# A change to a kernel

A Trainium2 kernel in raw Bass. Each change is traced through the code before it is run; then its result is given, and at the end why.

## The inputs

From the reference program:

~~~python
kernel_name = 'mk_conv_preact_d4_conv_nchw16_r4_77368a'
~~~

The reference program's inputs, by name, type and shape:

~~~text
x: float32 [8, 16, 128, 128]
L0_conv_w_experts: float32 [3, 16, 16, 3, 3]
L0_conv_bias: float32 [16]
L0_conv_fc_w: float32 [3, 16]
L0_conv_fc_b: float32 [3]
L1_conv_weight: float32 [16, 1, 3, 3]
L3_conv_w1: float32 [64, 128]
L3_conv_w2: float32 [64, 64]
L3_conv_w3: float32 [64, 64]
L3_conv_w4: float32 [64, 64]
L3_conv_w5: float32 [64, 64]
~~~

## The kernel

This version passes the check below. Parts that the changes do not touch are left out, as marked.

~~~python
from contextlib import ExitStack
import numpy as np
import concourse.bass as bass
from concourse import mybir
F32 = mybir.dt.float32
F32R = mybir.dt.float32r
ALU = mybir.AluOpType
ACT = mybir.ActivationFunctionType
AX = mybir.AxisListType
B, C, H, W = 8, 16, 128, 128
R = 8
K = H // R
P = R * C
N = K * W
Q = 4
KB = K // Q
CH = KB * W
EXPERTS = 3
HID = 64
M = P // 32
BOX = 17
RAD = BOX // 2
PITCH = W + BOX
EPS = 1e-5
WIN = 2 * R * C // 4
ORDER = (0, 2, 1, 3)
LAYERS = 4
CONSTS = {}
# ... lines 29 to 48 left out
        at, cols = 0, []
# ... lines 50 to 57 left out
def build(nc, x, w_experts, conv_bias, fc_w, fc_b, w_depth, w1, w2, w3, w4, w5, con_early, con_channel, con_late, out):
    with ExitStack() as ctx:
        def sb(name, shape, dtype=F32):
            return ctx.enter_context(nc.sbuf_tensor(name, shape, dtype))
        def pb(name, shape):
            return ctx.enter_context(nc.psum_tensor(name, shape, F32))
        def sem(name):
            return ctx.enter_context(nc.semaphore(name))
        def const(name, rows=None):
            table, at, n = CONSTS[name]
            return tables[table][0:rows or tables[table].shape[0], at:at + n]
        xs = sb("xs", [P, B * N])
        y0 = sb("y0", [P, K, W + 2])
# ... lines 71 to 85 left out
        NAT = 4 * P
        CHANNEL = con_channel.shape[1]
        LATE = con_late.shape[1]
# ... lines 89 to 103 left out
        fcT = sb("fcT", [C, EXPERTS])
        fcb = sb("fcb", [P, EXPERTS])
# ... lines 106 to 110 left out
        gs = [stat[:, k, 2:5] for k in range(4)]
        nv = [stat[:, k, 5:7] for k in range(4)]
        st = [stat[:, k, 7:9] for k in range(4)]
        pooled = sb("pooled", [C, 1])
        fcp = sb("fcp", [C, EXPERTS])
# ... lines 116 to 124 left out
        s_channel = sem("s_channel")
        s_late = sem("s_late")
        s_weights = sem("s_weights")
        x_loaded = sem("x_loaded")
        zeroed = sem("zeroed")
        setup_dve = sem("setup_dve")
        setup_pe = sem("setup_pe")
        setup_pool = sem("setup_pool")
        stat_step = [sem(f"stat_step{k}") for k in range(4)]
        sums_mm = [sem(f"sums_mm{k}") for k in range(4)]
        norm_step = [sem(f"norm_step{k}") for k in range(4)]
        y0_written = sem("y0_written")
        y1_written = sem("y1_written")
        y2_written = sem("y2_written")
        y3_written = sem("y3_written")
        y3_edges = sem("y3_edges")
        y2_scaled = sem("y2_scaled")
        box_rows = sem("box_rows")
        near_pairs_done = sem("near_pairs_done")
        near_pairs_first = sem("near_pairs_first")
        near_rows = sem("near_rows")
        matrices = sem("matrices")
        win0_in = sem("win0_in")
        win1_in = sem("win1_in")
        stack_in = [sem(f"stack_in{h}") for h in range(2)]
        conv_mm = [sem(f"conv_mm{k}") for k in range(3)]
        conv_evac = [sem(f"conv_evac{k}") for k in range(3)]
        route_step = sem("route_step")
        logits_mm = sem("logits_mm")
        route_exp = sem("route_exp")
# ... lines 155 to 166 left out
        ov = out.rearrange("b c (k r) w -> b r c k w", r=R)
        def sample(i, j=None):
            if j is None:
                return xs[:, bass.ds(i * N, N)]
            return xs[:, bass.ds(i * N + j * CH, CH)]
        def blocks(t, j):
            return t[:, j * KB:(j + 1) * KB, :]
        def rows2(c):
            return y2[:, BOX:BOX + K * PITCH].rearrange("p (k w) -> p k w", w=PITCH)[:, c * KB:(c + 1) * KB, 0:W]
        def own_rows(t, c):
            return t[:, 1 + c * KB:1 + (c + 1) * KB, :]
        STAT = Q + 5
        NORM = 2
        ROUTE = 6
        MIX = 5
        SPREAD = 5
        WIN0 = 14 * 16
        WIN1 = 12 * 16
        LOAD = 16
        STACK = 14 * 16
        Y0 = 8
        def zn(j, q, l, m):
            return j * (Q * LAYERS * M) + (q * LAYERS + l) * M + m + 1
        def clips(j, q):
            return (1, 3) if isinstance(j, int) and (j == B - 1 or j == B - 2 and q == 0) else ()
        def carried(j, q):
            return isinstance(j, int) and j == B - 1 and q < Q - 1
        def steps(j, q, l, m, counted):
            n = sum(LAYERS * len(counted(i, p)) for i in range(j + 1) for p in range(Q) if (i, p) < (j, q))
            c = counted(j, q)
            return n + l * len(c) + c.index(m) + 1
        def clip_n(j, q, l, m):
            return steps(j, q, l, m, clips)
        def relu_n(j, q, l, m):
            if not isinstance(j, int):
                return zn(j, q, l, m)
            return steps(j, q, l, m, lambda i, p: [a for a in range(M) if a not in clips(i, p)])
        def elus(l):
            return g_last if l == LAYERS - 1 else g
        def pair_banks(i, k, n):
            return pz[:, 2:4, :] if isinstance(i, int) and (i, k, n) in ((0, 0, 1), (0, 1, 1), (1, 0, 1)) else pc
        def chunk_bank(i, c):
            if isinstance(i, int) and i == 0:
                return pz[:, c, :] if c < 2 else pc[:, c - 2, :]
            return pc[:, c % 2, :]
        def loaded(i):
            return LOAD if isinstance(i, int) and i == 0 else LOAD * (i + 2)
        def has(i):
            return not isinstance(i, int) or 0 <= i < B
        def part_before(t, p):
            if p:
                return t - 1, p - 1
            return None if isinstance(t, int) and t == 1 else (t - 2, Q - 1)
        def rounds(eng, one):
            one(1)
            with eng.Fori(2, B - 3) as t:
                one(t)
            for t in range(B - 3, B + 1):
                one(t)
        def spread(eng, i):
            eng.wait_ge(mix_step, i * MIX + MIX)
            if not (isinstance(i, int) and i == 0):
                eng.wait_ge(conv_mm[0], 2 * i)
            mixed = wmix[:, 0, :].rearrange("p (o a b) -> p a b o", a=3, b=3)
            mask = const("tap_mask").rearrange("p (a r) -> p a r", a=3)
            for kh in range(3):
                part = tpart[:, kh - 1, :, :] if kh else t0[:, :, :]
                eng.tensor_tensor(
                    part.rearrange("p b (r o) -> p b r o", o=C),
                    mixed[:, kh, :, :].unsqueeze(2).to_broadcast([P, 3, 2, C]),
                    mask[:, kh, :].unsqueeze(1).unsqueeze(3).to_broadcast([P, 3, 2, C]), ALU.mult).then_inc(spread_step, 1)
            eng.wait_ge(spread_step, i * SPREAD + 2)
            eng.tensor_tensor(t0[:, :, :], t0[:, :, :], tpart[:, 0, :, :], ALU.add).then_inc(spread_step, 1)
            eng.wait_ge(spread_step, i * SPREAD + 4)
            eng.tensor_tensor(t0[:, :, :], t0[:, :, :], tpart[:, 1, :, :], ALU.add).then_inc(spread_step, 1)
        def around(y, win, h, last):
            a, b = h * WIN, WIN - h * WIN
            lo, hi = h * K // 2, (h + 1) * K // 2
            first, end = max(lo, 1), min(hi, K - 1)
            if last:
                return [(win[1][b + 3 * C:b + 4 * C, lo:end], y[0:C, lo + 1:end + 1])]
            return [(win[0][b:b + WIN, lo:hi], y[C:5 * C, lo:hi]),
                    (win[1][a:a + WIN, lo:hi], y[3 * C:7 * C, lo:hi]),
                    (win[0][a + C:a + WIN, lo:hi], y[0:3 * C, lo:hi]),
                    (win[0][a:a + C, first:hi], y[7 * C:P, first - 1:hi - 1]),
                    (win[1][b:b + 3 * C, lo:hi], y[5 * C:P, lo:hi])]
        def windows0(eng, i, halves, last):
            for h in halves:
                eng.wait_ge(y0_written, Y0 * i + Y0 // 2 * (h + 1))
                for dst, rows in around(y0, win0, h, False):
                    eng.dma_start(dst, rows).then_inc(win0_in, 16)
                dst, rows = ((win0[1][3 * C:4 * C, K - 1:K], y0[6 * C:7 * C, K - 1:K]) if h else
                             (win0[0][0:C, 0:1], y0[C:2 * C, 0:1]))
                eng.dma_start(dst, rows).then_inc(win0_in, 16)
            if last:
                eng.wait_ge(y0_written, Y0 * i + Y0)
                for h in range(2):
                    for dst, rows in around(y0, win0, h, True):
                        eng.dma_start(dst, rows).then_inc(win0_in, 16)
        def windows1(eng, i, halves, last):
            for h in halves:
                eng.wait_ge(y1_written, 2 * i + h + 1)
                for dst, rows in around(y1, win1, h, False):
                    eng.dma_start(dst, rows).then_inc(win1_in, 16)
            if last:
                eng.wait_ge(y1_written, 2 * i + 2)
                for h in range(2):
                    for dst, rows in around(y1, win1, h, True):
                        eng.dma_start(dst, rows).then_inc(win1_in, 16)
        def stacks(eng, i, h):
            eng.wait_ge(near_rows, Q * i + 2 * h + 2)
            if not (isinstance(i, int) and i == 0):
                eng.nop(nofuse=True)
                eng.wait_ge(z_mm, zn(i - 1, 2 * h + 1, 0, M - 1))
                eng.nop(nofuse=True)
            lo, hi = h * K // 2, (h + 1) * K // 2
            up, down = max(lo, 1), max(lo - 1, 0)
            for m in range(M):
                a, b = max(2 * m - 1, 0), min(2 * m + 3, R)
                top, bottom = C * (a - 2 * m + 1), C * (b - 2 * m)
                eng.dma_start(stack[m][top:3 * C, lo:hi], near_sum[C * a:C * (2 * m + 2), lo:hi]).then_inc(stack_in[h], 16)
                eng.dma_start(stack[m][3 * C:5 * C, lo:hi], y3[2 * C * m:2 * C * m + 2 * C, lo:hi, 1:W + 1]).then_inc(stack_in[h], 16)
                eng.dma_start(stack[m][5 * C:5 * C + bottom, lo:hi], near_sum[2 * C * m:C * b, lo:hi]).then_inc(stack_in[h], 16)
            eng.dma_start(stack[0][0:C, up:hi], near_sum[7 * C:P, up - 1:hi - 1]).then_inc(stack_in[h], 16)
            eng.dma_start(stack[3][7 * C:P, down:hi - 1], near_sum[0:C, down + 1:hi]).then_inc(stack_in[h], 16)
        block = ctx.enter_context(nc.Block())
        @block.sync
        def _(sp):
            def load(i):
                sp.dma_start(xs[:, bass.ds(i * N, N)].rearrange("p (k w) -> p k w", w=W), xv[i]).then_inc(x_loaded, 16)
            def load_rows(i, first, end):
                sp.dma_start(xs[first * C:end * C, i * N:(i + 1) * N].rearrange("p (k w) -> p k w", w=W),
                             xv[i][first:end]).then_inc(x_loaded, 16)
            load(0)
            sp.dma_start(tables[0], con_early).then_inc(s_early, 16)
            def store(j):
                sp.wait_ge(out_evac, Q * j + Q)
                sp.dma_start(ov[j] if isinstance(j, int) else ov[bass.ds(j, 1)].rearrange("b r c k w -> (b r) c k w"),
                             xs[:, bass.ds(j * N, N)].rearrange("p (k w) -> p k w", w=W)).then_inc(out_stored, 16)
            def one(t):
                if has(t - 2):
                    store(t - 2)
                if has(t + 1):
                    sp.wait_ge(conv_mm[1], 2 * (t + 1))
                    sp.nop(nofuse=True)
                    windows1(sp, t + 1, range(2), True)
                first = isinstance(t, int) and t == 1
                if first:
                    sp.wait_ge(x_loaded, loaded(4))
                    load(5)
                if has(t + 2):
                    sp.wait_ge(conv_mm[0], 2 * (t + 2))
                    sp.nop(nofuse=True)
                    windows0(sp, t + 2, range(2), True)
                if has(t):
                    stacks(sp, t, 0)
                    stacks(sp, t, 1)
                if first:
                    sp.wait_ge(x_loaded, loaded(5))
                    load(6)
                    sp.wait_ge(x_loaded, loaded(6))
                    load(7)
            sp.wait_ge(x_loaded, LOAD)
            sp.dma_start(tables[2], con_late).then_inc(s_late, 16)
            load_rows(1, 0, R // 2)
            sp.wait_ge(zeroed, N_ZEROED)
            windows0(sp, 0, (0,), True)
            load_rows(1, R // 2, R)
            sp.wait_ge(x_loaded, LOAD * 3)
            load(2)
            windows1(sp, 0, (0,), True)
            sp.wait_ge(conv_mm[0], 2)
            windows0(sp, 1, (0,), True)
            sp.wait_ge(x_loaded, loaded(2))
            load(3)
            sp.wait_ge(conv_mm[0], 4)
# ... lines 343 to 345 left out
            stacks(sp, 0, 0)
            sp.wait_ge(x_loaded, loaded(3))
            load(4)
            rounds(sp, one)
# ... lines 350 to 352 left out
        def _(pool):
            pool.memset(wnat[:, :, :], 0.0).then_inc(zeroed, 1)
            pool.memset(w5T[:, :], 0.0).then_inc(zeroed, 1)
            pool.memset(win1[0][:, 0, :], 0.0).then_inc(zeroed, 1)
            pool.memset(win1[1][:, K - 1, :], 0.0).then_inc(zeroed, 1)
            for at in (0, W + 1):
                pool.memset(y1[:, :, at:at + 1], 0.0).then_inc(zeroed, 1)
            pool.memset(y2[:, :], 0.0).then_inc(zeroed, 1)
            pool.memset(box_sum[:, 0, :], 0.0).then_inc(zeroed, 1)
            pool.memset(box_sum[:, K + 1, :], 0.0).then_inc(zeroed, 1)
            pool.memset(stack[0][:, 0, :], 0.0).then_inc(zeroed, 1)
            pool.memset(stack[3][:, K - 1, :], 0.0).then_inc(zeroed, 1)
            pool.wait_ge(zeroed, N_ZEROED)
            pool.wait_ge(s_early, 16)
            def scales(i, k):
                pool.wait_ge(stat_step[k], i * STAT + STAT)
                if k < 2 and not (isinstance(i, int) and i == 0):
                    pool.wait_ge((y0_written, y1_written)[k], (Y0, 2)[k] * i)
                pool.tensor_tensor(st[k][:, 0:1], nv[k][:, 1:2], const("neg_half"), ALU.pow).then_inc(norm_step[k], 1)
                pool.wait_ge(norm_step[k], i * NORM + 1)
                pool.nop(nofuse=True)
                pool.tensor_scalar(st[k][:, 1:2], gs[k][:, 0:1], st[k][:, 0:1], -1.0, ALU.mult, ALU.mult).then_inc(norm_step[k], 1)
            def mix(i):
                n = MIX * i
                src = [wc[:, e, :, :].rearrange("p o t -> p (o t)") for e in range(EXPERTS)]
                pool.wait_ge(route_step, i * ROUTE + ROUTE)
                pool.nop(nofuse=True)
                pool.tensor_scalar(wmix[:, 0, :], src[0], route[:, 0:1], None, ALU.mult).then_inc(mix_step, 1)
                for e in range(1, EXPERTS):
                    if e > 1:
                        pool.wait_ge(mix_step, n + 2 * e - 1)
                        pool.nop(nofuse=True)
                    pool.tensor_scalar(wmix[:, 1, :], src[e], route[:, e:e + 1], None, ALU.mult).then_inc(mix_step, 1)
                    pool.wait_ge(mix_step, n + 2 * e)
                    pool.tensor_tensor(wmix[:, 0, :], wmix[:, 0, :], wmix[:, 1, :], ALU.add).then_inc(mix_step, 1)
            def normal2(i, c):
                if c == 0:
                    pool.wait_ge(norm_step[2], i * NORM + NORM)
                    pool.wait_ge(box_rows, Q * i)
                rows = rows2(c)
                one, two = (st[2][:, n:n + 1].unsqueeze(2).to_broadcast([P, KB, W]) for n in range(2))
                pool.tensor_tensor(rows, sample(i, c).rearrange("p (k w) -> p k w", w=W), one, ALU.mult).then_inc(y2_scaled, 1)
                pool.wait_ge(y2_scaled, Q * i + c + 1 - Q)
                pool.tensor_tensor(rows, rows, two, ALU.add).then_inc(y2_written, 1)
            def edges3(i):
                pool.wait_ge(conv_mm[2], Q * i + Q)
                pool.nop(nofuse=True)
                for at in (0, W + 1):
                    pool.memset(y3[:, :, at:at + 1], 0.0).then_inc(y3_edges, 1)
            def near_sums(i, c):
                if c == 0:
                    for h in range(2):
                        pool.wait_ge(stack_in[h], STACK * i)
                pool.wait_ge(y3_edges, 2 * i + 2)
                pool.wait_ge(y3_written, 2 * i + c // 2 + 1)
                y, o = blocks(y3, c), blocks(near_sum, c)
                pool.tensor_tensor(o, y[:, :, 0:W], y[:, :, 1:W + 1], ALU.add).then_inc(near_pairs_done, 1)
                pool.wait_ge(near_pairs_done, Q * i + c - 1)
                if isinstance(i, int) and i == 0 and c == 2:
                    pool.wait_ge(near_rows, 2)
                pool.tensor_tensor(o, o, y[:, :, 2:W + 2], ALU.add).then_inc(near_rows, 1)
            def one(t):
                if has(t + 1):
                    scales(t + 1, 1)
                if has(t + 2):
                    mix(t + 2)
                    spread(pool, t + 2)
                if has(t):
                    edges3(t)
                    scales(t, 3)
                    for c in range(Q):
                        near_sums(t, c)
                if has(t + 3):
                    scales(t + 3, 0)
                if has(t + 1):
                    scales(t + 1, 2)
                    for c in range(Q):
                        normal2(t + 1, c)
            scales(0, 0)
            mix(0)
            spread(pool, 0)
            scales(0, 1)
            scales(1, 0)
            mix(1)
            spread(pool, 1)
            scales(2, 0)
            scales(0, 2)
            scales(1, 1)
            edges3(0)
            scales(0, 3)
            for c in range(2, Q):
                near_sums(0, c)
            mix(2)
            spread(pool, 2)
            scales(3, 0)
            scales(1, 2)
            for c in range(Q):
                normal2(1, c)
            rounds(pool, one)
        @block.scalar
        def _(act):
            act.dma_start(tables[1], con_channel).then_inc(s_channel, 16)
            with nc.allow_non_contiguous_dma(reason="small weights, once"):
                act.dma_start(wc_in[:, :, :], w_experts.rearrange("n o c a b -> c (n o) (a b)")).then_inc(s_channel, 16)
                act.dma_start(wd_in[:, :], w_depth.rearrange("c z a b -> c (z a b)")).then_inc(s_channel, 16)
                act.dma_start(bias_in[:, :], conv_bias.rearrange("(c z) -> c z", z=1)).then_inc(s_channel, 16)
                act.dma_start(fcT[:, :], fc_w.rearrange("n c -> c n")).then_inc(s_channel, 16)
            act.dma_start(fcb_in[:, :], fc_b.rearrange("(z n) -> z n", z=1)).then_inc(s_channel, 16)
            for p in range(2):
                act.dma_start(w1raw[p * HID:(p + 1) * HID, :], w1).then_inc(s_weights, 16)
                act.dma_start(w5raw[:, p, :], w5).then_inc(s_weights, 16)
            act.wait_ge(zeroed, 1)
            for p in range(2):
                for l, w in enumerate((w2, w3, w4)):
                    act.dma_start(wnat[p * HID:(p + 1) * HID, 1 + l, p * HID:(p + 1) * HID], w).then_inc(s_weights, 16)
            def normal0(i, c):
                if c == 0:
                    act.wait_ge(norm_step[0], i * NORM + NORM)
                    if not (isinstance(i, int) and i == 0):
                        act.wait_ge(win0_in, WIN0 * i)
                act.activation(blocks(y0, c)[:, :, 1:W + 1], sample(i, c).rearrange("p (k w) -> p k w", w=W), ACT.Identity,
                               bias=st[0][:, 1:2], scale=st[0][:, 0:1]).then_inc(y0_written, 1)
                if c % 2:
                    rows = slice((c - 1) * KB, (c + 1) * KB)
                    act.wait_ge(y0_written, Y0 * i + 2 * c)
                    act.copy(y0[:, rows, 0:1], y0[:, rows, 2:3]).then_inc(y0_written, 1)
                    act.copy(y0[:, rows, W + 1:W + 2], y0[:, rows, W - 1:W]).then_inc(y0_written, 1)
            def normal1(i, half):
                if half == 0:
                    act.wait_ge(norm_step[1], i * NORM + NORM)
                    if not (isinstance(i, int) and i == 0):
                        act.wait_ge(win1_in, WIN1 * i)
                rows = slice(half * K // 2, (half + 1) * K // 2)
                act.activation(y1[:, rows, 1:W + 1], sample(i).rearrange("p (k w) -> p k w", w=W)[:, rows, :], ACT.Abs,
                               bias=st[1][:, 1:2], scale=st[1][:, 0:1]).then_inc(y1_written, 1)
            def softmax_exp(i):
                act.wait_ge(route_step, i * ROUTE + 4)
                act.activation(ex[:, 0:EXPERTS], logit[:, :], ACT.Exp, bias=nmax[:, 0:1],
                               accum_out=ex[:, EXPERTS:EXPERTS + 1]).then_inc(route_exp, 1)
            def elu(j, q, l):
                def relu(m):
                    act.wait_ge(z_mm, zn(j, q, l, m))
                    act.activation(u[:, m, :], pz[:, m, :], ACT.Relu, scale=-1.0, bias=0.0).then_inc(relu_done, 1)
                def exp(m):
                    if m in clips(j, q):
                        act.wait_ge(clip_done, clip_n(j, q, l, m))
                        act.activation(u[:, m, :], u[:, m, :], ACT.Exp).then_inc(exp_done, 1)
                    else:
                        act.wait_ge(relu_done, relu_n(j, q, l, m))
                        act.activation(u[:, m, :], u[:, m, :], ACT.Exp, scale=-1.0).then_inc(exp_done, 1)
# ... lines 503 to 515 left out
            def one(t):
                first = isinstance(t, int) and t == 1
                for p in range(4):
                    for l in range(LAYERS):
                        at = 4 * p + l
                        elu(t - 1, p, l)
                        if has(t + 1):
                            if at - first in (4, 5):
                                normal1(t + 1, at - first - 4)
                        if has(t + 2):
                            if at == 5 + first:
                                softmax_exp(t + 2)
                            if at in (6, 7, 8, 9):
                                normal0(t + 2, at - 6)
            for c in range(Q):
                normal0(0, c)
            softmax_exp(0)
            windows0(act, 0, (1,), False)
            normal1(0, 0)
            normal1(0, 1)
            windows1(act, 0, (1,), False)
            softmax_exp(1)
            for c in range(Q):
                normal0(1, c)
            act.wait_ge(conv_mm[0], 2)
            windows0(act, 1, (1,), False)
# ... lines 542 to 548 left out
            stacks(act, 0, 1)
            rounds(act, one)
        @block.tensor
        def _(pe):
            def group_sums(i, k, freed=None):
                pe.wait_ge(stat_step[k], i * STAT + Q + 2)
                if freed:
                    pe.wait_ge(stat_step[freed[1]], freed[0] * STAT + Q + 3)
                last = pe.matmul(psm[:, 16 * k:16 * k + 2], const("group"), ms[k][:, :], start=True, stop=True)
                if k == 0:
                    last = pe.matmul(psm[:, 2:3], const("chan"), ms[k][:, 0:1], start=True, stop=True)
                last.then_inc(sums_mm[k], 1)
            def logits(i):
                pe.wait_ge(route_step, i * ROUTE + 2)
                pe.matmul(psm[:, 8:8 + EXPERTS], const("ones", C), fcp[:, :], start=True, stop=True).then_inc(logits_mm, 1)
            def box_band(i, c, d):
                if d == 0:
                    if isinstance(i, int) and i == 0:
                        pe.wait_ge(conv_evac[0], Q + max(c - 1, 0))
                    elif c >= 2:
                        pe.wait_ge(conv_evac[2], Q * i + c - 1)
                    elif has(i + 1):
                        pe.wait_ge(conv_evac[0], Q * (i + 1) + c + 3)
                    else:
                        pe.wait_ge(conv_evac[1], Q * i + Q)
                    if isinstance(i, int) and i == 0 and c == 0:
                        pe.wait_ge(matrices, 1)
                    pe.wait_ge(box_rows, Q * i + c + 1)
                if d == 2 and c < Q - 1:
                    pe.wait_ge(box_rows, Q * i + c + 2)
                mm = pe.matmul(chunk_bank(i, c), box_mat[:, d, :], box_sum[:, c * KB + d:(c + 1) * KB + d, RAD:RAD + W],
                               start=d == 0, stop=d == 2)
                if d == 2:
                    mm.then_inc(conv_mm[2], 1)
            def conv_taps(i, k, n, taps):
                if taps[0] == 0:
# ... lines 585 to 590 left out
                    elif k == 1:
                        if isinstance(i, int) and i == 0:
                            pe.wait_ge(setup_dve, SETUP_DVE)
                        else:
                            pe.wait_ge(conv_evac[2], Q * i)
                        pe.wait_ge(win1_in, WIN1 * i + WIN1)
                    else:
                        if not own:
                            pe.wait_ge(conv_evac[1], Q * i)
                        pe.wait_ge(spread_step, SPREAD * i + SPREAD)
                        pe.wait_ge(win0_in, WIN0 * i + WIN0)
                    pe.nop(nofuse=True)
                mat, win = (t1, win1) if k else (t0, win0)
# ... lines 604 to 630 left out
            def last_layer(j, q):
                pe.wait_ge(g_written, zn(j, q, LAYERS - 1, M - 1))
                for m in range(M):
                    last = pe.matmul(po[32 * m:32 * m + 32, :], w5T[:, :], elus(LAYERS - 1)[:, m, :],
                                     start=True, stop=True)
                last.then_inc(out_mm, 1)
            def one(t):
                first = isinstance(t, int) and t == 1
                for p in range(4):
                    for l in range(LAYERS):
# ... lines 641 to 675 left out
                            if at == 12:
                                conv_taps(t + 1, 1, 1, (2,))
                        if has(t + 2):
                            if at == 13:
                                conv_taps(t + 2, 0, 0, (0, 1))
                            if at == 14:
                                conv_taps(t + 2, 0, 0, (2,))
                            if at == 15:
                                conv_taps(t + 2, 0, 1, (0, 1))
                        if at == 3 + first and has(t + 1):
                            group_sums(t + 1, 1)
                        if at == 4 + first and has(t + 2):
                            logits(t + 2)
                        if at == 9 and has(t):
                            group_sums(t, 3)
                        if at == 10 and has(t + 3):
                            group_sums(t + 3, 0)
                        if at == 14 and has(t + 1):
                            group_sums(t + 1, 2)
            def spread_channels():
                pe.wait_ge(s_channel, 16 * N_CHANNEL_DMA)
                pe.matmul(pc[:, 0, 0:EXPERTS * C * 9], const("spread", C), wc_in[:, :, :].rearrange("c n t -> c (n t)"),
                          start=True, stop=True)
                pe.matmul(pc[:, 0, 500:509], const("spread", C), wd_in[:, :], start=True, stop=True)
                pe.matmul(pc[:, 0, 510:511], const("spread", C), bias_in[:, :], start=True, stop=True)
                pe.matmul(pc[:, 0, 440:440 + EXPERTS], const("ones", 1), fcb_in[:, :], start=True, stop=True).then_inc(setup_pe, 1)
# ... lines 702 to 705 left out
            pe.wait_ge(s_late, 16)
            pe.wait_ge(setup_dve, 3)
            for n in range(4):
                last = pe.transpose(pz[:, :, :].rearrange("p a n -> p (a n)")[:, n * P:(n + 1) * P], wnat[:, n, :], const("ident"))
# ... lines 710 to 737 left out
        def _(dve):
            def setup_natural():
                dve.wait_ge(s_weights, 16 * N_WEIGHT_DMA)
                dve.wait_ge(zeroed, 2)
                dve.tensor_reduce(w1eff[:, :], w1raw[:, :].rearrange("p (c e) -> p c e", e=8), AX.X, ALU.add).then_inc(setup_dve, 1)
                dve.wait_ge(setup_dve, 2)
                for p in range(2):
                    half = slice(p * HID, (p + 1) * HID)
                    for at in range(5 * C * p, 5 * C * p + 3 * C, C):
                        dve.tensor_copy(wnat[half, 0, at:at + C], w1eff[half, :])
                    last = dve.tensor_scalar(wnat[half, 0, (3 + p) * C:(4 + p) * C], w1eff[half, :], -1.0, None, ALU.mult)
                last.then_inc(setup_dve, 1)
            def setup_channels():
                dve.wait_ge(setup_pe, 1)
                dve.tensor_copy(wc[:, :, :, :].rearrange("p n o t -> p (n o t)"), pc[:, 0, 0:EXPERTS * C * 9])
                dve.tensor_copy(wd[:, :], pc[:, 0, 500:509])
                dve.tensor_copy(bias0[:, :], pc[:, 0, 510:511])
                dve.tensor_copy(fcb[:, :], pc[:, 0, 440:440 + EXPERTS]).then_inc(setup_dve, 1)
            def setup_transposed():
                dve.wait_ge(setup_pe, 2)
                dve.tensor_copy(wT[:, :, :].rearrange("p m n -> p (m n)"), pz[:, 0, :]).then_inc(setup_dve, 1)
                dve.wait_ge(setup_pe, 3)
                for p in range(2):
                    dve.tensor_scalar(w5T[p * HID:(p + 1) * HID, C * p:C * p + C], po[p * HID:(p + 1) * HID, 16:16 + C],
                                      0.025, None, ALU.mult).then_inc(setup_dve, 1)
            def setup_depthwise():
                dve.wait_ge(s_late, 16)
                for kh in range(3):
                    for kw in range(3):
                        if kh:
                            dve.wait_ge(setup_dve, 4 + 3 * kh + kw)
                            dve.scalar_tensor_tensor(out=t1[:, kw, :], in0=const(f"tap{kh}"), scalar=wd[:, 3 * kh + kw:3 * kh + kw + 1],
                                                     in1=t1[:, kw, :], op0=ALU.mult, op1=ALU.add).then_inc(setup_dve, 1)
                        else:
                            dve.tensor_scalar(t1[:, kw, :], const("tap0"), wd[:, kw:kw + 1], None, ALU.mult).then_inc(setup_dve, 1)
            def chunk_stats(i, k, c):
                if k == 0:
                    if c == 0:
                        dve.wait_ge(x_loaded, loaded(i))
                else:
                    dve.wait_ge(conv_evac[k - 1], Q * i + (ORDER.index(c) if k < 3 else c) + 1)
                dve.nop(nofuse=True)
                dve.bn_stats(bn[k][:, c, :], sample(i, c)).then_inc(stat_step[k], 1)
            def merge_stats(i, k):
                dve.wait_ge(stat_step[k], i * STAT + Q)
                dve.nop(nofuse=True)
                dve.bn_aggr(ms[k][:, :], bn[k][:, :, :].rearrange("p q s -> p (q s)")).then_inc(stat_step[k], 1)
                dve.wait_ge(stat_step[k], i * STAT + Q + 1)
                dve.scalar_tensor_tensor(out=ms[k][:, 1:2], in0=ms[k][:, 0:1], scalar=ms[k][:, 0:1], in1=ms[k][:, 1:2],
                                         op0=ALU.mult, op1=ALU.add).then_inc(stat_step[k], 1)
            def group_var(i, k):
                n = 3 if k == 0 else 2
                dve.wait_ge(sums_mm[k], i + 1)
                dve.tensor_copy(gs[k][:, 0:n], psm[:, 16 * k:16 * k + n]).then_inc(stat_step[k], 1)
                dve.wait_ge(stat_step[k], i * STAT + Q + 3)
                dve.scalar_tensor_tensor(out=nv[k][:, 0:1], in0=gs[k][:, 0:1], scalar=gs[k][:, 0:1], in1=gs[k][:, 1:2],
                                         op0=ALU.mult, op1=ALU.subtract).then_inc(stat_step[k], 1)
                dve.wait_ge(stat_step[k], i * STAT + Q + 4)
                dve.tensor_scalar(nv[k][:, 1:2], nv[k][:, 0:1], -1.0, EPS, ALU.mult, ALU.add).then_inc(stat_step[k], 1)
            def pool_features(i):
                dve.wait_ge(norm_step[0], i * NORM + NORM)
                dve.tensor_scalar(pooled[:, :], gs[0][0:C, 2:3], st[0][0:C, 0:1], st[0][0:C, 1:2], ALU.mult, ALU.add).then_inc(route_step, 1)
                dve.wait_ge(route_step, i * ROUTE + 1)
                dve.tensor_scalar(fcp[:, :], fcT[:, :], pooled[:, 0:1], None, ALU.mult).then_inc(route_step, 1)
            def softmax_in(i):
                dve.wait_ge(logits_mm, i + 1)
                dve.tensor_tensor(logit[:, :], psm[:, 8:8 + EXPERTS], fcb[:, :], ALU.add).then_inc(route_step, 1)
                dve.wait_ge(route_step, i * ROUTE + 3)
                dve.tensor_reduce(nmax[:, :], logit[:, :], AX.X, ALU.max, negate=True).then_inc(route_step, 1)
            def route_out(i):
                dve.wait_ge(route_exp, i + 1)
                dve.reciprocal(nmax[:, :], ex[:, EXPERTS:EXPERTS + 1]).then_inc(route_step, 1)
                dve.wait_ge(route_step, i * ROUTE + 5)
                dve.tensor_scalar(route[:, :], ex[:, 0:EXPERTS], nmax[:, 0:1], None, ALU.mult).then_inc(route_step, 1)
            def evacuate(i, k, c):
                if k < 2:
                    dve.wait_ge(conv_mm[k], 2 * i + c % 2 + 1)
                    o = pair_banks(i, k, c % 2)[:, c // 2, :]
                else:
# ... lines 817 to 827 left out
            def elu(j, q, l):
                def clip(m):
                    dve.wait_ge(z_mm, zn(j, q, l, m))
                    dve.tensor_scalar(u[:, m, :], pz[:, m, :], 0.0, None, ALU.min).then_inc(clip_done, 1)
                def join(l, m, q=q):
                    dve.wait_ge(exp_done, zn(j, q, l, m))
                    dve.scalar_tensor_tensor(out=elus(l)[:, m, :], in0=u[:, m, :], scalar=-1.0, in1=pz[:, m, :],
                                             op0=ALU.add, op1=ALU.max).then_inc(g_written, 1)
                if not clips(j, q):
                    for m in range(M):
# ... lines 838 to 850 left out
            def output(j, q):
                dve.wait_ge(out_mm, Q * j + q + 1)
                dve.tensor_tensor(sample(j, q), po[:, :], sample(j, q), ALU.add).then_inc(out_evac, 1)
            def box_scan(i, c):
                if c == 0:
                    if not (isinstance(i, int) and i == 0):
                        dve.wait_ge(conv_mm[2], Q * i)
                        for h in range(2):
                            dve.wait_ge(stack_in[h], STACK * i)
                dve.wait_ge(y2_written, Q * i + c + 1)
                n = KB * PITCH
                dve.tensor_tensor_scan(own_rows(box_sum, c).rearrange("p k w -> p (k w)"), y2[:, c * n + BOX:(c + 1) * n + BOX],
                                       y2[:, c * n:(c + 1) * n], 0.0, ALU.add, ALU.subtract).then_inc(box_rows, 1)
            def normal3(i, h):
                if h == 0:
                    dve.wait_ge(norm_step[3], i * NORM + NORM)
                rows = slice(h * K // 2, (h + 1) * K // 2)
                dve.tensor_scalar(y3[:, rows, 1:W + 1], sample(i).rearrange("p (k w) -> p k w", w=W)[:, rows, :], st[3][:, 0:1],
                                  st[3][:, 1:2], ALU.mult, ALU.add).then_inc(y3_written, 1)
            def normal2_first():
                dve.wait_ge(norm_step[2], NORM)
                dve.wait_ge(zeroed, N_ZEROED)
                for c in range(Q):
                    dve.tensor_scalar(rows2(c), sample(0, c).rearrange("p (k w) -> p k w", w=W), st[2][:, 0:1], st[2][:, 1:2],
                                      ALU.mult, ALU.add).then_inc(y2_written, 1)
            def near_first():
                normal3(0, 0)
                normal3(0, 1)
                dve.wait_ge(y3_edges, 2)
                dve.wait_ge(y3_written, 2)
                for c in range(2):
                    y, o = blocks(y3, c), blocks(near_sum, c)
                    dve.tensor_tensor(o, y[:, :, 0:W], y[:, :, 1:W + 1], ALU.add).then_inc(near_pairs_first, 1)
                    dve.wait_ge(near_pairs_first, c + 1)
                    dve.tensor_tensor(o, o, y[:, :, 2:W + 2], ALU.add).then_inc(near_rows, 1)
            def one(t):
                first = isinstance(t, int) and t == 1
                for p in range(4):
                    for l in range(LAYERS):
# ... lines 890 to 939 left out
                                evacuate(t, 2, 2)
                                chunk_stats(t, 3, 1)
                                chunk_stats(t, 3, 2)
                            if at == 8:
                                evacuate(t, 2, 3)
                                chunk_stats(t, 3, 3)
                                merge_stats(t, 3)
                            if at == 9:
                                group_var(t, 3)
                            if at in (10, 11):
                                normal3(t, at - 10)
                        if has(t + 2):
                            if at == 3 + first:
                                pool_features(t + 2)
                            if at == 4 + first:
                                softmax_in(t + 2)
                            if at == 6 + first:
                                route_out(t + 2)
                            if at == 14:
                                evacuate(t + 2, 0, 0)
                                evacuate(t + 2, 0, 2)
                            if at == 15:
                                chunk_stats(t + 2, 1, 0)
                                chunk_stats(t + 2, 1, 2)
                        if has(t + 3):
                            if at == 7:
# ... lines 966 to 972 left out
                                group_var(t + 3, 0)
            def evacuate_pair(i, k, n):
                for c in (n, n + 2):
                    evacuate(i, k, c)
            def stats_of(i, k, chunks):
                for c in chunks:
                    chunk_stats(i, k, c)
            for c in range(Q):
                chunk_stats(0, 0, c)
            merge_stats(0, 0)
            group_var(0, 0)
            setup_channels()
            pool_features(0)
            softmax_in(0)
            setup_natural()
            setup_transposed()
            route_out(0)
            setup_depthwise()
            for d, side in enumerate(("above", "own", "below")):
                last = dve.tensor_copy(box_mat[:, d, :], const(f"box_{side}"))
            last.then_inc(matrices, 1)
            evacuate_pair(0, 0, 0)
            stats_of(0, 1, (0, 2))
            evacuate_pair(0, 0, 1)
            stats_of(0, 1, (1, 3))
            merge_stats(0, 1)
            group_var(0, 1)
            stats_of(1, 0, range(Q))
            merge_stats(1, 0)
            group_var(1, 0)
            pool_features(1)
            softmax_in(1)
            stats_of(2, 0, range(Q))
            merge_stats(2, 0)
            route_out(1)
            group_var(2, 0)
            pool_features(2)
            softmax_in(2)
            evacuate_pair(0, 1, 0)
            stats_of(0, 2, (0, 2))
            evacuate_pair(0, 1, 1)
            stats_of(0, 2, (1, 3))
            merge_stats(0, 2)
            group_var(0, 2)
            normal2_first()
            for c in range(Q):
                box_scan(0, c)
            evacuate_pair(1, 0, 0)
            evacuate_pair(1, 0, 1)
# ... lines 1022 to 1047 left out
SETUP_DVE = 6 + 9
N_ZEROED = 11
N_CHANNEL_DMA = 6
N_WEIGHT_DMA = 4 + 6
_INS = ["x", "L0_conv_w_experts", "L0_conv_bias", "L0_conv_fc_w", "L0_conv_fc_b", "L1_conv_weight",
        "L3_conv_w1", "L3_conv_w2", "L3_conv_w3", "L3_conv_w4", "L3_conv_w5"]
def kernel(**inputs):
# ... lines 1055 to 1060 left out
    for name, a in given.items():
        arrays[f"in_{name}_dram"] = a
        args.append(nc.dram_tensor(f"in_{name}_dram", a.shape, mybir.dt.from_np(a.dtype), kind="ExternalInput").ap())
    args.append(nc.dram_tensor("out_0_dram", (B, C, H, W), F32, kind="ExternalOutput").ap())
# ... lines 1065 to 1068 left out
~~~

## The check

Each version is built for the chip and then run in the instruction-level simulator with its race detector on. The run must end, and the outputs must be finite and agree with the reference within bounds. A version can fail by a data race, a semaphore race, a deadlock, NaN or inf, wrong values, a read of memory that it has not written, or a refusal by the build. The simulator fills memory that was never written with NaN and refuses most reads of bytes that still belong to an earlier tile.

## Change 1, to the kernel above

~~~diff
--- before.py
+++ after.py
@@ -139,6 +139,7 @@
         y3_written = sem("y3_written")
         y3_edges = sem("y3_edges")
         y2_scaled = sem("y2_scaled")
+        y0_scaled = sem("y0_scaled")
         box_rows = sem("box_rows")
         near_pairs_done = sem("near_pairs_done")
         near_pairs_first = sem("near_pairs_first")
@@ -311,13 +312,13 @@
                     sp.nop(nofuse=True)
                     windows1(sp, t + 1, range(2), True)
                 first = isinstance(t, int) and t == 1
-                if first:
-                    sp.wait_ge(x_loaded, loaded(4))
-                    load(5)
                 if has(t + 2):
                     sp.wait_ge(conv_mm[0], 2 * (t + 2))
                     sp.nop(nofuse=True)
                     windows0(sp, t + 2, range(2), True)
+                if first:
+                    sp.wait_ge(x_loaded, loaded(4))
+                    load(5)
                 if has(t):
                     stacks(sp, t, 0)
                     stacks(sp, t, 1)
@@ -365,6 +366,11 @@
             pool.wait_ge(zeroed, N_ZEROED)
             pool.wait_ge(s_early, 16)
             def scales(i, k):
+                pool.wait_ge(stat_step[k], i * STAT + Q + 3)
+                pool.tensor_tensor(nv[k][:, 0:1], gs[k][:, 0:1], gs[k][:, 0:1], ALU.mult).then_inc(stat_step[k], 1)
+                pool.wait_ge(stat_step[k], i * STAT + Q + 4)
+                pool.nop(nofuse=True)
+                pool.tensor_scalar(nv[k][:, 1:2], gs[k][:, 1:2], nv[k][:, 0:1], EPS, ALU.subtract, ALU.add).then_inc(stat_step[k], 1)
                 pool.wait_ge(stat_step[k], i * STAT + STAT)
                 if k < 2 and not (isinstance(i, int) and i == 0):
                     pool.wait_ge((y0_written, y1_written)[k], (Y0, 2)[k] * i)
@@ -372,6 +378,17 @@
                 pool.wait_ge(norm_step[k], i * NORM + 1)
                 pool.nop(nofuse=True)
                 pool.tensor_scalar(st[k][:, 1:2], gs[k][:, 0:1], st[k][:, 0:1], -1.0, ALU.mult, ALU.mult).then_inc(norm_step[k], 1)
+            def pool_features(i):
+                pool.wait_ge(norm_step[0], i * NORM + NORM)
+                if isinstance(i, int) and i == 0:
+                    pool.wait_ge(s_channel, 16 * N_CHANNEL_DMA)
+                else:
+                    pool.wait_ge(route_step, i * ROUTE)
+                pool.nop(nofuse=True)
+                pool.tensor_scalar(pooled[:, :], gs[0][0:C, 2:3], st[0][0:C, 0:1], st[0][0:C, 1:2], ALU.mult, ALU.add).then_inc(route_step, 1)
+                pool.wait_ge(route_step, i * ROUTE + 1)
+                pool.nop(nofuse=True)
+                pool.tensor_scalar(fcp[:, :], fcT[:, :], pooled[:, 0:1], None, ALU.mult).then_inc(route_step, 1)
             def mix(i):
                 n = MIX * i
                 src = [wc[:, e, :, :].rearrange("p o t -> p (o t)") for e in range(EXPERTS)]
@@ -394,6 +411,21 @@
                 pool.tensor_tensor(rows, sample(i, c).rearrange("p (k w) -> p k w", w=W), one, ALU.mult).then_inc(y2_scaled, 1)
                 pool.wait_ge(y2_scaled, Q * i + c + 1 - Q)
                 pool.tensor_tensor(rows, rows, two, ALU.add).then_inc(y2_written, 1)
+            def normal0(i, c):
+                if c == 0:
+                    pool.wait_ge(norm_step[0], i * NORM + NORM)
+                    pool.wait_ge(win0_in, WIN0 * i)
+                rows = blocks(y0, c)[:, :, 1:W + 1]
+                one, two = (st[0][:, n:n + 1].unsqueeze(2).to_broadcast([P, KB, W]) for n in range(2))
+                pool.tensor_tensor(rows, sample(i, c).rearrange("p (k w) -> p k w", w=W), one, ALU.mult).then_inc(y0_scaled, 1)
+                pool.wait_ge(y0_scaled, Q * i + c + 1 - 3 * Q)
+                pool.tensor_tensor(rows, rows, two, ALU.add).then_inc(y0_written, 1)
+                if c % 2:
+                    half = slice((c - 1) * KB, (c + 1) * KB)
+                    pool.wait_ge(y0_written, Y0 * i + 2 * c)
+                    pool.nop(nofuse=True)
+                    pool.tensor_copy(y0[:, half, 0:1], y0[:, half, 2:3]).then_inc(y0_written, 1)
+                    pool.tensor_copy(y0[:, half, W + 1:W + 2], y0[:, half, W - 1:W]).then_inc(y0_written, 1)
             def edges3(i):
                 pool.wait_ge(conv_mm[2], Q * i + Q)
                 pool.nop(nofuse=True)
@@ -415,6 +447,9 @@
                 if has(t + 1):
                     scales(t + 1, 1)
                 if has(t + 2):
+                    pool.wait_ge(box_rows, Q * t + Q)
+                    for c in range(Q):
+                        normal0(t + 2, c)
                     mix(t + 2)
                     spread(pool, t + 2)
                 if has(t):
@@ -424,18 +459,22 @@
                         near_sums(t, c)
                 if has(t + 3):
                     scales(t + 3, 0)
+                    pool_features(t + 3)
                 if has(t + 1):
                     scales(t + 1, 2)
                     for c in range(Q):
                         normal2(t + 1, c)
             scales(0, 0)
+            pool_features(0)
             mix(0)
             spread(pool, 0)
             scales(0, 1)
             scales(1, 0)
+            pool_features(1)
             mix(1)
             spread(pool, 1)
             scales(2, 0)
+            pool_features(2)
             scales(0, 2)
             scales(1, 1)
             edges3(0)
@@ -445,6 +484,7 @@
             mix(2)
             spread(pool, 2)
             scales(3, 0)
+            pool_features(3)
             scales(1, 2)
             for c in range(Q):
                 normal2(1, c)
@@ -525,8 +565,6 @@
                         if has(t + 2):
                             if at == 5 + first:
                                 softmax_exp(t + 2)
-                            if at in (6, 7, 8, 9):
-                                normal0(t + 2, at - 6)
             for c in range(Q):
                 normal0(0, c)
             softmax_exp(0)
@@ -789,16 +827,6 @@
                 n = 3 if k == 0 else 2
                 dve.wait_ge(sums_mm[k], i + 1)
                 dve.tensor_copy(gs[k][:, 0:n], psm[:, 16 * k:16 * k + n]).then_inc(stat_step[k], 1)
-                dve.wait_ge(stat_step[k], i * STAT + Q + 3)
-                dve.scalar_tensor_tensor(out=nv[k][:, 0:1], in0=gs[k][:, 0:1], scalar=gs[k][:, 0:1], in1=gs[k][:, 1:2],
-                                         op0=ALU.mult, op1=ALU.subtract).then_inc(stat_step[k], 1)
-                dve.wait_ge(stat_step[k], i * STAT + Q + 4)
-                dve.tensor_scalar(nv[k][:, 1:2], nv[k][:, 0:1], -1.0, EPS, ALU.mult, ALU.add).then_inc(stat_step[k], 1)
-            def pool_features(i):
-                dve.wait_ge(norm_step[0], i * NORM + NORM)
-                dve.tensor_scalar(pooled[:, :], gs[0][0:C, 2:3], st[0][0:C, 0:1], st[0][0:C, 1:2], ALU.mult, ALU.add).then_inc(route_step, 1)
-                dve.wait_ge(route_step, i * ROUTE + 1)
-                dve.tensor_scalar(fcp[:, :], fcT[:, :], pooled[:, 0:1], None, ALU.mult).then_inc(route_step, 1)
             def softmax_in(i):
                 dve.wait_ge(logits_mm, i + 1)
                 dve.tensor_tensor(logit[:, :], psm[:, 8:8 + EXPERTS], fcb[:, :], ALU.add).then_inc(route_step, 1)
@@ -949,8 +977,6 @@
                             if at in (10, 11):
                                 normal3(t, at - 10)
                         if has(t + 2):
-                            if at == 3 + first:
-                                pool_features(t + 2)
                             if at == 4 + first:
                                 softmax_in(t + 2)
                             if at == 6 + first:
@@ -982,7 +1008,6 @@
             merge_stats(0, 0)
             group_var(0, 0)
             setup_channels()
-            pool_features(0)
             softmax_in(0)
             setup_natural()
             setup_transposed()
@@ -1000,13 +1025,11 @@
             stats_of(1, 0, range(Q))
             merge_stats(1, 0)
             group_var(1, 0)
-            pool_features(1)
             softmax_in(1)
             stats_of(2, 0, range(Q))
             merge_stats(2, 0)
             route_out(1)
             group_var(2, 0)
-            pool_features(2)
             softmax_in(2)
             evacuate_pair(0, 1, 0)
             stats_of(0, 2, (0, 2))
~~~

### Trace

1. Hunks in order.
   - New semaphore `y0_scaled`.
   - SP: `load(5)` in round 1 moves behind `windows0(sp, 3, ...)`. Touches `x_loaded` and `xs` slot 5.
   - Pool `scales`: two new ops on `nv[k]` and `gs[k]`, raising `stat_step[k]` to +8 and +9.
   - Pool `pool_features`: `pooled`, `fcp`, `route_step` +1 and +2.
   - Pool `normal0`: `y0`, `y0_scaled`, `y0_written`.
   - Pool round: a `box_rows` wait, `normal0(t+2)`, and `pool_features(t+3)`. Setup calls features 0 to 3.
   - ACT: rounds lose `normal0(t+2)`; setup keeps its calls.
   - DVE: loses the two variance ops and every `pool_features`.
   - Left out in part: constants, `conv_taps`, `elu`, `evacuate`, `kernel`, `layer`, and the middle of `one` on PE and DVE.

2. Variance arithmetic. The old code formed mean² − E2, then negated it and added EPS. The new one forms `nv0 = gs0*gs0`, then `(gs1 - nv0) + EPS`. The values are the same. Operands are [P,1] SBUF fp32 on Pool, with no PSUM, and a wait stands between each producer and reader. The count is 4 + 1 + 1 + 1 on DVE and 2 on Pool, which is 9 = `STAT`.

3. Does `stat_step[k]`, now raised by two engines, let DVE's next `bn_stats` meet Pool's wait at +8 or +9?
   - k=0: `stats_of(1, 0, ...)` follows `softmax_in(0)`. That waits `logits_mm`, PE waits `route_step` 2, and Pool adds this after `norm_step[0]`. In rounds, the printed `has(t + 3)` block starts at 7, while `softmax_in(t + 2)` is at 4 or 5.
   - k=1: `chunk_stats(t + 2, 1, 0)` at 15 follows `evacuate(t + 2, 0, 0)`. Its convolution waits `spread_step` of t+2, and Pool issues that spread after `scales(t+1, 1)`.
   - k=2: `box_scan` waits `y2_written`, which follows the scales. For sample 0, `normal2_first` waits `norm_step[2]`.
   - k=3: `normal3` waits `norm_step[3]` before the next round's statistics.
   
   These chains also protect `gs[k]` from being overwritten early.

4. `route_step`. For i=0, Pool waits `s_channel` 96, covering `fcT`, and adds 1 and 2. DVE adds 3 to 6. For i=3, Pool waits 18, already required by `mix(2)`, and reaches 20; DVE reaches 24. For i=7, the wait is 42, which `mix(6)` met in the same round. The next `fcp` write is behind `route_out`, which is behind the logits matmul that read `fcp`. No foreign increment meets a wait here.

5. `normal0(3, c)` at t=1. `scales(3, 0)` waited `y0_written` 24, so the last ACT writes to `y0` are complete. `win0_in` must reach 672, which is three samples of 224, so all window DMAs have read `y0`.
   - `y0_scaled` waits `12 + c + 1 - 12`, or 1 to 4. For i=5 they are 9 to 12, and for i=7, 17 to 20.
   - `y0_written` is 26 before the first edge copies and 28 after them. It is 30 before the second pair and 32 at the end. `windows0` waits 28 and 32.
   - Edge copies stay within each Pool core's own partitions and follow a wait.
   - `evacuate(3, 0, ...)` overwrites x only after a convolution that waited `win0_in` 896, hence after every Pool read of that sample.

6. Can the new `box_rows` wait close a cycle? At t=1 Pool waits 8. `box_scan(1, ...)` needs `normal2(1)`, issued in Pool setup, and the stacks of sample 0. At t=4 it waits 20; `normal2(4)` was issued in round 3. Pool features for t+2 are also from before the round, so `softmax_in(t+2)` does not wait on the blocked Pool. `scales(t+1, 1)` comes before the wait and can release ACT `normal1(t+1)`. The last `normal0` is at t=6, waiting 28. No cycle is visible, though the scan's position is unprinted.

7. The moved load. `load(5)` now waits until window DMAs of sample 3 are issued. `loaded(4)` = 96 is already covered by earlier loads, and slot 5 is first needed by statistics in round 2. Slots are per sample, so no bytes are reused. `load(6)` and `load(7)` still follow in order.

8. What else did the DVE `route_step` increment order? PE executes `psm[:, 16 * k:16 * k + 2]` for group sums and `psm[:, 8:8 + EXPERTS]` for logits. With k=1 the former is columns 16 and 17, while logits are 8 to 10. These fp32 columns start 32 bytes apart, well within one 2 KiB bank if `psm` is one bank. Its allocation is not printed, but these indices span only a small part of one bank. The Trainium skill's page "PSUM — Partial Sum Buffer" says that two engines must not touch one bank and quadrant together, even at disjoint columns.

9. Follow t=2. PE issues `group_sums(3, 1)` at 3 and signals `sums_mm[1]`. DVE `group_var(3, 1)` waits for 4, then its `tensor_copy` reads `psm`. PE issues `logits(4)` at 4, behind only this printed wait:
   `pe.wait_ge(route_step, i * ROUTE + 2)`, value 26.
   
   Before the change, 26 came from DVE's `pool_features(4)` at 3. With `group_var(3, 1)` ahead of it on DVE, that increment carried completion of the bank read. Now Pool supplies 26 at the end of round 1, in `pool_features(t + 3)`, before round 2's group sum exists. It carries nothing about `group_var(3, 1)`.

10. Does Pool's chain recover the order elsewhere? In setup it does: `logits(1)` follows `group_var(1, 0)`'s `stat_step[0]`, then scales and features. In rounds, `logits(t+2)` uses features from the preceding round. `group_sums(t+1, 1)` waits only for merge progress before its own write. For t=1 the places are 4 and 5, again with `route_step` 20 coming from setup.

11. Could a layer or box wait rescue it? PE layer work waits `g_written`, and box bands wait `box_rows`, both raised by DVE. Their exact positions relative to `group_var(t+1, 1)` are left out. A join before the copy orders nothing about it; a later box scan could. Thus the lost edge is visible, while the absence of a substitute is not fully visible. PE's queue order cannot order a DVE read between its two writes.

12. The other `psm` writes keep DVE guards: `group_sums(t, 3)` waits for the merge at 8, after the softmax read, and sample sums similarly wait for DVE merge steps. Arithmetic, counts, new operands and the Pool writes to `y0` close. The strongest suspicion is the shared PSUM bank: PE logits against the DVE copy of `group_var(t+1, 1)`, first possible in round 1. The forecast is a data race reported there, held with moderate confidence because an unprinted PE wait could restore the edge.

Verdict before the run: it fails with a data race (chance of passing: 42 in 100).

### Result

The version failed with a data race.

~~~text
RaceCondition: Single-core race (core 0)
READ(fcb) without proper synchronization with prior op WRITE(fcb) which is DVE instruction #11, but this READ is only synchronized with DVE instructions through #7.
Prior Instruction I-5898 : DVE TensorCopy out=[dt.float32@fcb_set:[[3, 128], [1, 3]]] in=[dt.float32@pc_set+440:[[1024, 128], [1, 3]]]  update:S[setup_dve]++1
Current Instruction I-5900 : DVE TensorTensor wait:S[logits_mm]>=1 out=[dt.float32@logit_set:[[3, 128], [1, 3]]] in=[dt.float32@psm_set+8:[[512, 128], [1, 3]], dt.float32@fcb_set:[[3, 128], [1, 3]]] op=AluOpType.add  update:S[route_step]++1
~~~

## Trying a fix

The message names `fcb`, not the `psm` bank that the trace suspected. `softmax_in(0)` reads `fcb`, which the last copy of `setup_channels` writes as DVE instruction 11 and signals by `setup_dve` 1. Four `bn_stats`, `bn_aggr`, one merge step and the copy of `group_var(0, 0)` make seven; the four copies of `setup_channels` are 8 to 11. The removed `pool_features(0)` on DVE waited for its own `route_step` 1, after instruction 11. Now `logits_mm` 1 descends from Pool's `route_step` 2 and `stat_step[0]`, so it covers only 7. A repair must make DVE wait for `setup_dve` 1 before the read; later samples inherit it. The same lost DVE edge leaves round logits unordered against the `psm` copy of `group_var(t + 1, 1)`, as steps 8 to 10 say; PE can wait for that copy's count.

~~~diff
--- before.py
+++ after.py
@@ -724,4 +724,5 @@
                             group_sums(t + 1, 1)
                         if at == 4 + first and has(t + 2):
+                            pe.wait_ge(stat_step[1], (t + 1) * STAT + Q + 3)
                             logits(t + 2)
                         if at == 9 and has(t):
@@ -1009,4 +1010,5 @@
             group_var(0, 0)
             setup_channels()
+            dve.wait_ge(setup_dve, 1)
             softmax_in(0)
             setup_natural()
~~~

`setup_dve` 1 is raised by the `fcb` copy itself, and the later increments come behind the wait, so the read is ordered. `stat_step[1]` at `Q + 3` is raised by the `psm` copy, and Pool's two later increments are ordered after it. The main risk is a deadlock if the left-out `group_var(t + 1, 1)` stood behind `softmax_in(t + 2)`; it likely stands one step earlier. Another lost DVE edge in left-out lines remains possible. Chance of passing: 75 in 100.

The patched version passed the check.

The run bears out the `fcb` repair and shows no deadlock from the new PE wait; the patched version was not run on a chip. The `setup_dve` wait cures the reported race. The `stat_step[1]` wait was not tested alone, and the cause's "leaves round logits unordered" is firmer than the printed lines allow, since left-out waits might order them. The "must" of the cause is too strict: a wait of PE for `setup_dve` 1 before `logits(0)` would also have carried the `fcb` copy to the read.

## Why change 1 failed

The deciding rule is that a read needs a synchronized write even on one engine, and that a wait carries only what came before the increments it descends from. The Trainium skill's page "VectorE: DVE Perf Modes" agrees: the DRAIN after an op does not make a read-after-write safe, and in a measured `tensor_copy` case the last columns written were read stale. `fcb` has three columns and its reader is the next DVE op, so a chip can be harmed when `logits_mm` is already met (not run).

The trace in hindsight. The outcome was reached by another pair. Step 8 asked the right question, what DVE's `route_step` increments had ordered, but followed only `psm`; the `fcb` copy before `softmax_in(0)` was never examined.

Step 12 is false in its forecast of "a data race reported there": the race met is in setup, between I-5898 and I-5900. Step 6 is false in "The last `normal0` is at t=6, waiting 28": `has(t + 2)` ends at t=5, where the wait is 24.

The message's `psm` row of 512 fp32, 2 KiB, supports step 8's reading of one bank. The PSUM race of steps 9 to 11 rested partly on left-out lines and no run reported it. The patched version guards that place with a wait on `stat_step[1]`, so its pass does not show whether the race was there.

To carry over. When a semaphore's increments move from one engine to another, list every earlier write and read of the old engine that those increments covered, and check that each later access that conflicts with one, on the same engine too, is still ordered behind it.
